# Graph message layer with GRU update and routed feed-forward, eight batches

A Trainium2 kernel in raw Bass, and a series of changes to it. Each change is traced through the code, then its result is given.

The first phase walks eight batches: the vector engine takes moments and normalises, the tensor engine transposes and multiplies values split into a high and a low part, and the scalar engine applies the activations. A GRU-style gate updates the nodes in `xall`, and a rank over `W` picks the rows that gpsimd scatters into `sel`. The second phase loads those rows into `Xs`, runs the feed-forward part per batch and scatters the updated rows into the output. Buffers such as `adjb`, `xn` and `wk` are reused between the phases. Counting semaphores order all engines and transfers, with counts that grow by a fixed number per batch.

## The inputs

The reference program's inputs, by name, type and shape:

~~~text
x: float32 [8, 1024, 128]
adj: float32 [8, 1024, 1024]
L0_gnn_w_se: float32 [3, 128]
L0_gnn_b_se: float32 [3]
L0_gnn_conv1_w: float32 [128, 128, 1]
L0_gnn_bn1_g: float32 [128]
L0_gnn_bn1_b: float32 [128]
L0_gnn_bn1_m: float32 [128]
L0_gnn_bn1_v: float32 [128]
L0_gnn_conv2_w: float32 [128, 128, 17]
L0_gnn_bn2_g: float32 [128]
L0_gnn_bn2_b: float32 [128]
L0_gnn_bn2_m: float32 [128]
L0_gnn_bn2_v: float32 [128]
L0_gnn_w_msg: float32 [128, 128]
L0_gnn_b_msg: float32 [128]
L0_gnn_w_ih: float32 [384, 256]
L0_gnn_b_ih: float32 [384]
L0_gnn_w_hh: float32 [384, 128]
L0_gnn_b_hh: float32 [384]
L0_ffn_attention_mask: float32 [8, 1, 1, 2048]
L0_ffn_wr: float32 [128, 1]
L0_ffn_br: float32 [1]
L0_ffn_w1: float32 [128, 512]
L0_ffn_b1: float32 [512]
L0_ffn_w2: float32 [512, 128]
L0_ffn_b2: float32 [128]
~~~

## The kernel

This version passes the check below. Parts that the changes do not touch are left out, as marked.

~~~python
from contextlib import ExitStack
import numpy as np
import concourse.bass as bass
from concourse import mybir
F32 = mybir.dt.float32
F32R = mybir.dt.float32r
BF16 = mybir.dt.bfloat16
U32, I32 = mybir.dt.uint32, mybir.dt.int32
ALU = mybir.AluOpType
ACT = mybir.ActivationFunctionType
P = 128
B = 8
N = 1024
T = N // P
D = 128
HALF = 512
NH = N // HALF
TH = HALF // P
K2 = 17
PAD = K2 // 2
HID = 4 * D
HT = HID // D
NU = T * NH
S = 3
EPS = 1e-5
KEEP = N // 2 - 1
NE, NA = 2, 4
NX = 4
ROW = 2 * D + 2
R_W, R_AT = 2 * D, 2 * D + 1
NXS = 7
LAG = 3
W_AT = 11
EARLY = {11: 0, 13: 1, 15: 2}
C_ID, C_TRI, C_MASK = 0, P, 2 * P
U_HI, U_LO, U_ONE, V_HI, V_LO, V_ONE = range(6)
N_CONST = 2 * P + 6
def constants():
    c = np.zeros((P, N_CONST), np.float32)
    c[:, C_ID:C_ID + P] = np.eye(P)
    c[:, C_TRI:C_TRI + P] = np.tril(np.ones((P, P)), -1)
    m = c[:, C_MASK:]
    for j in range(2):
        for i in range(S):
            r = S * j + i
            m[0 + r, U_HI] = 1
            m[32 + r, U_LO] = 1
            for q in (0, 32):
                m[q + r, V_HI if j == 0 else V_LO] = -2
            m[64 + r, U_HI if j == 0 else U_LO] = 1
            m[64 + r, V_ONE] = 1
            m[96 + r, U_ONE] = 1
            m[96 + r, V_HI if j == 0 else V_LO] = 1
    return c
(V_G1, V_B1, V_M1, V_V1, V_G2, V_B2, V_M2, V_V2) = range(8)
V_BIH, V_BHH, V_F1, V_F2, V_BR, V_BSE, V_MSG = 8, 11, 14, 18, 19, 20, 21
V_WR = V_MSG + D
N_LOADED = V_WR + D
V_SC1, V_SC2, V_SH1, V_SH2, V_T1, V_T2, V_GB, V_NHB, V_EXP = (
    N_LOADED + k for k in (0, 1, 2, 3, 4, 5, 6, 8, 9))
N_VEC = V_EXP + T
# ... lines 62 to 64 left out
N_W = W_F2 + HID
def rows_of_embedding(a):
    r = np.zeros((P,) + a.shape[1:], a.dtype)
    for q in range(4):
        for j in range(2):
            r[32 * q + S * j:32 * q + S * (j + 1)] = a
    return r
def lay_out(i):
    g = {k.split("_", 1)[1]: np.asarray(v) for k, v in i.items() if k.startswith("L0_")}
    vecs = [g["gnn_bn1_g"], g["gnn_bn1_b"], g["gnn_bn1_m"], g["gnn_bn1_v"],
            g["gnn_bn2_g"], g["gnn_bn2_b"], g["gnn_bn2_m"], g["gnn_bn2_v"],
            *g["gnn_b_ih"].reshape(3, D), *g["gnn_b_hh"].reshape(3, D),
            *g["ffn_b1"].reshape(HT, D), g["ffn_b2"], np.repeat(g["ffn_br"], P),
            rows_of_embedding(g["gnn_b_se"])]
    vec = np.concatenate([np.stack(vecs, 1), np.tile(g["gnn_b_msg"], (P, 1)),
                          np.tile(g["ffn_wr"].T, (P, 1))], 1)
    ih = g["gnn_w_ih"].reshape(3, D, 2, D).transpose(3, 0, 2, 1).reshape(D, 6 * D)
    hh = g["gnn_w_hh"].reshape(3, D, D).transpose(2, 0, 1).reshape(D, 3 * D)
    f2 = g["ffn_w2"].reshape(HT, P, D).transpose(1, 0, 2).reshape(P, HT * D)
    wall = np.concatenate([g["gnn_conv1_w"][:, :, 0].T, rows_of_embedding(g["gnn_w_se"]).T,
                           g["gnn_w_msg"].T, ih, hh, g["ffn_w1"], f2], 1)
    conv2 = g["gnn_conv2_w"].transpose(1, 2, 0).reshape(D, K2 * D)
    return vec, wall, conv2
def build(nc, x, adj, vectors, weights, conv2_w, const, out):
    ctx = ExitStack()
    with ctx:
        def sb(name, shape, dt=F32):
            return ctx.enter_context(nc.sbuf_tensor(name, shape, dt))
        def bank(name):
            return ctx.enter_context(nc.psum_tensor(name, [P, HALF], F32))
        def sem(name):
            return ctx.enter_context(nc.semaphore(name))
        def f32(ap):
            return ap.bitcast(F32)
# ... lines 99 to 101 left out
        def mask(k):
            return cst[:, C_MASK + k:C_MASK + k + 1]
        vec = sb("vec", [P, N_VEC])
        def col(k, n=1):
            return vec[:, k:k + n]
# ... lines 107 to 110 left out
        def weight(at):
            return lambda k: wall[:, k, at:at + D]
        xall = sb("xall", [P, NX, T, D])
        adjb = sb("adjb", [P, T, N])
        xn = sb("xn", [P, T, D])
# ... lines 116 to 119 left out
        ve2 = sb("ve2", [P, T])
        mean2, rstd2 = sb("mean2", [P, B, T]), sb("rstd2", [P, B, T])
        xT = sb("xT", [P, 2, N])
        xTH = sb("xTH", [P, 2, N], F32R)
        xTL = sb("xTL", [P, 2, N], F32R)
        wk = sb("wk", [P, N])
        hH = sb("hH", [P, N + 2 * PAD], F32R)
        hL = sb("hL", [P, N + 2 * PAD], F32R)
        sH = sb("sH", [P, N], F32R)
        sL = sb("sL", [P, N], F32R)
        U = sb("U", [P, N], F32R)
        V = sb("V", [P, N], F32R)
        xcH = sb("xcH", [P, N], F32R)
        xcL = sb("xcL", [P, N], F32R)
        nmH, nmL = sH, sL
        msgF = sb("msgF", [P, T, D])
        tr = sb("tr", [P, NH, HALF])
        tz = sb("tz", [P, NH, HALF])
        ga = sb("ga", [P, NH, HALF])
        gn = sb("gn", [P, NH, HALF])
        E = tr
        A = [tz[:, 0, :], tz[:, 1, :], ga[:, 0, :], ga[:, 1, :]]
        flat = adjb[:, :, :].rearrange("p t n -> p (t n)")
        raw_w, raw_c2 = flat[:, 0:N_W], flat[:, N_W:N_W + K2 * D]
        Xs = flat[:, 0:NXS * TH * ROW].rearrange("p (s c r) -> p s c r", s=NXS, c=TH)
        xflat = xall[:, :, :, :].rearrange("p s t d -> p (s t d)")
        g = [[xflat[:, j * HALF:(j + 1) * HALF] for j in range(HT)],
             [xflat[:, (HT + j) * HALF:(HT + j + 1) * HALF] for j in range(2)] + [xT[:, 0, half_] for half_ in
                                                                                  (slice(0, HALF), slice(HALF, N))]]
        Y = wk[:, :].rearrange("p (q n) -> p q n", q=2)
        O = xn[:, :, :].rearrange("p (q c) d -> p q c d", q=2)
        gH = [[t[:, half_] for t in (a, c) for half_ in (slice(0, HALF), slice(HALF, N))]
              for a, c in ((U, V), (xcH, xcL))]
        gL = [[t[:, half_] for t in (a, c) for half_ in (slice(0, HALF), slice(HALF, N))]
              for a, c in ((hH, hL), (sH, sL))]
        R = sb("R", [P, 2, T, ROW])
        W = sb("W", [P, N])
        junk = sb("junk", [P, 2, N + P], BF16)
        acc = sb("acc", [P, 3, T])
        wv = sb("wv", [P, T])
        ridx = sb("ridx", [P, 2, T], U32)
        sel = [nc.dram_tensor(f"sel{b}", (HALF, ROW), F32).ap() for b in range(B)]
        N_PARAM = 9
        D0, D1 = bank("D0"), bank("D1")
        M0, M1 = bank("M0"), bank("M1")
        N0, N1 = bank("N0"), bank("N1")
        C0, C1 = bank("C0"), bank("C1")
        Db, Mb, Nb, Cb = (D0, D1), (M0, M1), (N0, N1), (C0, C1)
        w_in, c2_in, cst_in = sem("w_in"), sem("c2_in"), sem("cst_in")
        vec_in = sem("vec_in")
        x_in = [sem("x_in0"), sem("x_in1")]
        x0_in = sem("x0_in")
        adj_in = sem("adj_in")
# ... lines 173 to 189 left out
        q1_ok, q2_ok, d_ok, e_ok, o_ok = (sem("q1_ok"), sem("q2_ok"), sem("d_ok"), sem("e_ok"),
                                          sem("o_ok"))
        back_ps, x1_ok = sem("back_ps"), sem("x1_ok")
        xn2_ok, base_ok, row_id, prod_ok, dot_ok, w_ok = (
            sem("xn2_ok"), sem("base_ok"), sem("row_id"), sem("prod_ok"), sem("dot_ok"), sem("w_ok"))
# ... lines 195 to 197 left out
        base_out = [sem("base_out0"), sem("base_out1")]
        sel_in = [sem(f"sel_in{k}") for k in range(NXS)]
        t_ps, xsH_ok, xsL_ok = sem("t_ps"), sem("xsH_ok"), sem("xsL_ok")
        f1_ps, g_ok, gH_ok, gL_ok = sem("f1_ps"), sem("g_ok"), sem("gH_ok"), sem("gL_ok")
        y_ps, y_ok, yb_ps, O_ok = sem("y_ps"), sem("y_ok"), sem("yb_ps"), sem("O_ok")
        out_done = [sem("out_done0"), sem("out_done1")]
        def wait(eng, s, b, per, k):
            v = b * per + k
            if not isinstance(v, int) or v > 0:
                eng.wait_ge(s, v)
        block = ctx.enter_context(nc.Block())
        def over_batches(eng, step):
            for b in range(B):
                step(b, b % 2, b == 0, b == B - 1)
        def tile(h, k):
            return slice(h * HALF + k * P, h * HALF + (k + 1) * P)
        def half(h):
            return slice(h * HALF, (h + 1) * HALF)
        x_v = x.rearrange("b (t p) d -> b p t d", p=P)
        adj_v = adj.rearrange("b (t p) m -> b p t m", p=P)
        out_v = out.rearrange("b (t p) d -> b p t d", p=P)
        out_rows = out.rearrange("b n d -> (b n) d")
        def scattered(q, b):
            wait_sel, wait_base = 16 * T * (b // 2), 16 * (b // 2)
            return (sel_out[q], wait_sel), (base_out[q], wait_base)
        PIECES = [(raw_w[:, 0:W_IH], wall[:, :, 0:W_IH]), (raw_c2, wc2[:, :, :]),
                  (raw_w[:, W_IH:], wall[:, :, W_IH:])]
        @block.sync
        def _(sp):
            def load_x(b):
                if b > 1:
                    sp.wait_ge(x_in[b % 2], 16 * (b // 2))
                sp.dma_start(xall[:, b % NX, :, :], x_v[b]).then_inc(x_in[b % 2], 16)
            def load_adj(b):
                if b == 0:
                    sp.wait_ge(wL_ok, len(PIECES))
                else:
                    sp.wait_ge(k_ps, NU * b)
                sp.dma_start(adjb[:, :, :], adj_v[b]).then_inc(adj_in, 16)
            def store_base(b):
                sp.wait_ge(base_ok, b + 1)
                if b > 1:
                    sp.wait_ge(base_out[b % 2], 16 * (b // 2))
                sp.dma_start(out_v[b], R[:, b % 2, :, D:2 * D]).then_inc(base_out[b % 2], 16)
            def load_sel(b):
                sp.wait_ge(sel_out[b % 2], 16 * T * (b // 2 + 1))
                if b >= NXS:
                    o_ = b - NXS
                    sp.wait_ge(out_done[o_ % 2], 16 * TH * (o_ // 2 + 1))
                sp.dma_start(Xs[:, b % NXS, :, :], sel[b].rearrange("(c p) r -> p c r", p=P)).then_inc(
                    sel_in[b % NXS], 16)
            for h, landed in ((0, x0_in), (1, x_in[0])):
                hs = slice(h * TH, (h + 1) * TH)
                sp.dma_start(xall[:, 0, hs, :], x_v[0][:, hs]).then_inc(landed, 16)
            sp.dma_start(cst[:, :], const).then_inc(cst_in, 16)
            sp.dma_start(vec[:, 0:N_LOADED], vectors).then_inc(vec_in, 16)
# ... lines 254 to 276 left out
        def _(pool):
            nc.gpsimd.memset(col(V_EXP, T), -0.5).then_inc(prep_pool, 1)
            pool.wait_ge(prep_pool, 1)
            def inv_std(b):
                wait(pool, agg, b, 1, 1)
                nc.gpsimd.tensor_tensor(rstd[:, :], ve[:, :], col(V_EXP, T), ALU.pow).then_inc(rstd_ok, 1)
            def inv_std2(b):
                wait(pool, agg2, b, 1, 1)
                nc.gpsimd.tensor_tensor(rstd2[:, b, :], ve2[:, :], col(V_EXP, T), ALU.pow).then_inc(rstd2_ok, 1)
# ... lines 286 to 291 left out
            def row_numbers(b, q):
                for s_, v in scattered(q, b):
                    if v > 0:
                        pool.wait_ge(s_, v)
                nc.gpsimd.iota(R[:, q, :, R_AT:R_AT + 1].bitcast(I32), [[P, T], [1, 1]], base=b * N,
                               channel_multiplier=1).then_inc(row_id, 1)
            def base_rows(b, q):
                pool.wait_ge(xn2_ok, b + 1)
                nc.gpsimd.tensor_tensor(R[:, q, :, D:2 * D], xall[:, b % NX, :, :], R[:, q, :, 0:D],
                                        ALU.add).then_inc(base_ok, 1)
            def rows_by_rank(b, q):
                pool.wait_ge(ridx_ok, b + 1)
                pool.wait_ge(base_ok, b + 1)
                pool.wait_ge(row_id, b + 1)
                pool.wait_ge(w_ok, b + 1)
                for t in range(T):
                    nc.gpsimd.indirect_dma_start(
                        sel[b], bass.IndirectOffsetOnAxis(ap=ridx[:, q, t:t + 1], axis=0),
                        R[:, q, t, :], None, bounds_check=HALF - 1,
                        oob_is_err=False).then_inc(sel_out[q], 16)
            def rows_home(b, p):
                pool.wait_ge(base_out[p], 16 * (b // 2 + 1))
                for c in range(TH):
                    n = P if c < TH - 1 else KEEP - (TH - 1) * P
                    pool.wait_ge(O_ok, TH * b + c + 1)
                    at = Xs[0:n, b % NXS, c, R_AT:R_AT + 1].bitcast(U32)
                    nc.gpsimd.indirect_dma_start(
                        out_rows, bass.IndirectOffsetOnAxis(ap=at, axis=0), O[0:n, p, c, :], None,
                        bounds_check=B * N - 1, oob_is_err=False).then_inc(out_done[p], 16)
            def step(b, q, first, last):
                if not last:
                    inv_std(b + 1)
                if not first:
                    inv_std2(b - 1)
                    if b > 1:
                        rows_by_rank(b - 2, q)
                    row_numbers(b - 1, 1 - q)
                    base_rows(b - 1, 1 - q)
            over_batches(pool, step)
            def ffn_step(b, q, first, last):
                if first:
                    inv_std2(B - 1)
                    row_numbers(B - 1, 1)
                    base_rows(B - 1, 1)
                rows_home(b, q)
                if first:
                    rows_by_rank(B - 2, 0)
                if b == TH - 1:
                    rows_by_rank(B - 1, 1)
            over_batches(pool, ffn_step)
        @block.scalar
        def _(act):
            def relu_conv1(b, q):
                for h in range(NH):
                    wait(act, c1_ps, b, NH, h + 1)
                    if h == 0:
                        wait(act, xcL_ok, b - 1, NH, NH)
                    nc.scalar.activation(wk[:, half(h)], Db[h][:, :], ACT.Relu, bias=col(V_SH1),
                                         scale=col(V_SC1)).then_inc(h_ok, 1)
                    if h == 0:
                        wait(act, c2_ps, b - 1, NH, NH)
                    nc.scalar.activation(hH[:, PAD + h * HALF:PAD + (h + 1) * HALF], Db[h][:, :], ACT.Relu,
                                         bias=col(V_SH1), scale=col(V_SC1)).then_inc(hH_ok, 1)
            def embed(b):
# ... lines 356 to 363 left out
                for h in range(NH):
                    wait(act, s_ok, b, 2 * NH, 2 * h + 2)
                    nc.scalar.activation(sH[:, half(h)], wk[:, half(h)], ACT.Copy).then_inc(sH_ok, 1)
                for h in range(NH):
                    hs = half(h)
# ... lines 369 to 373 left out
            def relu_msg(b):
                for h in range(NH):
                    wait(act, mb_ok, b, NH, h + 1)
                    m = msgF[:, h * TH:(h + 1) * TH, :]
                    nc.scalar.activation(m, m, ACT.Relu).then_inc(msg_ok, 1)
            def bn2(b, h):
                wait(act, c2_ps, b, NH, h + 1)
                wait(act, sL_ok, b, NH, NH)
                nc.scalar.activation(wk[:, half(h)], Cb[h][:, :], ACT.Identity, bias=col(V_SH2),
                                     scale=col(V_SC2)).then_inc(c2_ok, 1)
            def conv_hi(b, h):
                wait(act, pre_ok, b, NH, h + 1)
                nc.scalar.activation(xcH[:, half(h)], wk[:, half(h)], ACT.Relu).then_inc(xcH_ok, 1)
            def row_of_weights(b, h, bank_):
                wait(act, wt_ps, b, NH, h + 1)
                nc.scalar.activation(W[:, half(h)], bank_[:, :], ACT.Copy).then_inc(W_ok, 1)
            def exps(b):
                for u in range(NU):
# ... lines 392 to 401 left out
                    if b > 0 and u in (W_AT + 1, W_AT + 2):
                        row_of_weights(b - 1, u - W_AT - 1, Cb[u - W_AT - 1])
            def copy_xT(b, q):
                for h in range(NH):
                    wait(act, xT_ps, b, NH, h + 1)
                    if h == 0:
                        wait(act, d_ok, b - 2, NH, NH)
                    nc.scalar.activation(xT[:, q, half(h)], Db[h][:, :], ACT.Copy).then_inc(xT_ok, 1)
                    nc.scalar.activation(xTH[:, q, half(h)], Db[h][:, :], ACT.Copy).then_inc(xTH_ok, 1)
            def hi_of_nmp(b):
                for h in range(NH):
                    wait(act, nm_ps, b, NU, NU - NH + h + 1)
                    nc.scalar.activation(nmH[:, half(h)], Nb[h][:, :], ACT.Copy).then_inc(nmH_ok, 1)
            def gates(b, h):
                r, z, nh = (M0, M1, D1) if h == 0 else (C0, C1, N1)
                wait(act, gate_ps, b, 8, 4 * h + 1)
                wait(act, o_ok, b - 1, NH, h + 1)
                nc.scalar.activation(ga[:, h, :], nh[:, :], ACT.Identity, bias=col(V_NHB),
                                     scale=0.5).then_inc(ga_ok, 1)
                wait(act, gate_ps, b, 8, 4 * h + 2)
                nc.scalar.activation(tr[:, h, :], r[:, :], ACT.Tanh, bias=col(V_GB), scale=0.5).then_inc(tr_ok, 1)
                wait(act, gate_ps, b, 8, 4 * h + 3)
                nc.scalar.activation(tz[:, h, :], z[:, :], ACT.Tanh, bias=col(V_GB + 1), scale=0.5).then_inc(tz_ok, 1)
            def candidate(b, h):
                wait(act, q2_ok, b, NH, h + 1)
                wait(act, back_ps, b - 1, NH, NH)
                nc.scalar.activation(gn[:, h, :], ga[:, h, :], ACT.Tanh, bias=col(V_BIH + 2)).then_inc(gn_ok, 1)
            nc.scalar.preload_act_table(ACT.Exp)
            act.wait_ge(w_in, 16)
            for n, (raw, dst) in enumerate(PIECES):
                if n == 1:
                    copy_xT(0, 0)
                    act.wait_ge(c2_in, 16)
                nc.scalar.activation(dst[:, 0], raw, ACT.Copy).then_inc(wH_ok, 1)
            act.wait_ge(prep_dve, N_PARAM)
            def step(b, q, first, last):
                relu_conv1(b, q)
                if not first:
                    candidate(b - 1, 1)
                embed(b)
                relu_msg(b)
                bn2(b, 0)
                exps(b)
                if not last:
                    copy_xT(b + 1, 1 - q)
                hi_of_nmp(b)
                gates(b, 0)
                candidate(b, 0)
                gates(b, 1)
            over_batches(act, step)
            def hi_of_sel(b, p):
                wait(act, t_ps, b, 1, 1)
                nc.scalar.activation(xTH[:, 0, half(p)], Db[p][:, :], ACT.Copy).then_inc(xsH_ok, 1)
            def gelu(b, p, j):
                wait(act, f1_ps, b, HT, j + 1)
                wait(act, gL_ok, b - 2, HT, j + 1)
                nc.scalar.activation(g[p][j], Cb[j % 2][:, :], ACT.Gelu_apprx_tanh,
                                     bias=col(V_F1 + j)).then_inc(g_ok, 1)
            def hi_of_gelu(b, p, j):
                wait(act, g_ok, b, HT, j + 1)
                wait(act, y_ps, b - 2, 1, 1)
                nc.scalar.activation(gH[p][j], g[p][j], ACT.Copy).then_inc(gH_ok, 1)
            def update(b, p):
                wait(act, y_ps, b, 1, 1)
                wait(act, yb_ps, b - 2, 1, 1)
                nc.scalar.activation(Y[:, p, :], Nb[p][:, :], ACT.Identity, bias=col(V_F2)).then_inc(y_ok, 1)
            def ffn_step(b, q, first, last):
                if first:
                    hi_of_sel(0, 0)
                for j in range(HT):
                    gelu(b, q, j)
                    if first and j == 0:
                        candidate(B - 1, 1)
                    if j > 0:
                        hi_of_gelu(b, q, j - 1)
                    elif not first:
                        hi_of_gelu(b - 1, 1 - q, HT - 1)
                    if j == 1 and not last:
                        hi_of_sel(b + 1, 1 - q)
                    if j == 1 and not first:
                        update(b - 1, 1 - q)
                    if b == 1 and j == 3:
                        row_of_weights(B - 1, 0, M1)
                    if b == 2 and j == 1:
                        row_of_weights(B - 1, 1, M1)
            over_batches(act, ffn_step)
            hi_of_gelu(B - 1, 1, HT - 1)
            update(B - 1, 1)
        @block.vector
        def _(dve):
            TS, TT, STT = nc.vector.tensor_scalar, nc.vector.tensor_tensor, nc.vector.scalar_tensor_tensor
            def moments(b, mean, ve, stats, mom1, mom2, agg):
                for t in range(T):
                    if isinstance(b, int) and b == 0 and stats is stats1 and t % TH == 0:
                        dve.wait_ge((x0_in, x_in[0])[t // TH], 16)
                    nc.vector.bn_stats(st[:, t, :], xall[:, b % NX, t, :]).then_inc(stats, 1)
                (me, mo), (ve_, vo) = ((st[:, :, k], st[:, :, k + 3]) for k in (1, 2))
                wait(dve, stats, b, T, T)
                TT(msum[:, :], me, mo, ALU.add)
                TT(mdif[:, :], me, mo, ALU.subtract)
                TS(vsum[:, :], ve_, 1.0 / D, EPS, ALU.mult, ALU.add).then_inc(mom1, 1)
                wait(dve, mom1, b, 1, 1)
                TS(mean, msum[:, :], 0.5, None, ALU.mult)
                STT(mdif[:, :], mdif[:, :], 0.25, mdif[:, :], ALU.mult, ALU.mult)
                STT(vsum[:, :], vo, 1.0 / D, vsum[:, :], ALU.mult, ALU.add).then_inc(mom2, 1)
                wait(dve, mom2, b, 1, 1)
                TT(ve, vsum[:, :], mdif[:, :], ALU.add).then_inc(agg, 1)
            def moments1(b):
                moments(b, mean[:, :], ve[:, :], stats1, mom1, mom2, agg)
            def moments2(b):
                wait(dve, x1_ok, b, NH, NH)
                moments(b, mean2[:, b, :], ve2[:, :], st2, mo21, mo22, agg2)
            def normalise(b):
                wait(dve, rstd_ok, b, 1, 1)
                for t in range(T):
                    i = TS(xn[:, t, :], xall[:, b % NX, t, :], mean[:, t:t + 1], rstd[:, t:t + 1],
                           ALU.subtract, ALU.mult)
                    if t % TH == TH - 1:
                        i.then_inc(xn_ok, 1)
            moments1(0)
            normalise(0)
            dve.wait_ge(vec_in, 16)
            dve.wait_ge(prep_pool, 5)
            n_dve = 0
            def small(ins, chained=True):
                nonlocal n_dve
                ins.then_inc(prep_dve, 1)
                n_dve += 1
                if chained:
                    dve.wait_ge(prep_dve, n_dve)
            small(TT(col(V_SC1), col(V_G1), col(V_T1), ALU.mult), False)
            small(TT(col(V_SC2), col(V_G2), col(V_T2), ALU.mult))
            small(TT(col(V_T1), col(V_M1), col(V_SC1), ALU.mult), False)
            small(TT(col(V_T2), col(V_M2), col(V_SC2), ALU.mult))
            small(TT(col(V_SH1), col(V_B1), col(V_T1), ALU.subtract), False)
            small(TT(col(V_SH2), col(V_B2), col(V_T2), ALU.subtract), False)
            small(TT(col(V_GB, 2), col(V_BIH, 2), col(V_BHH, 2), ALU.add))
            small(TS(col(V_GB, 2), col(V_GB, 2), 0.5, None, ALU.mult), False)
            small(TS(col(V_NHB), col(V_BHH + 2), 0.5, None, ALU.mult), False)
            assert n_dve == N_PARAM
            def lo_of_weights(n):
                raw, dst = PIECES[n]
                dve.wait_ge(wH_ok, n + 1)
                TT(dst[:, 1], raw, f32(dst[:, 0]), ALU.subtract).then_inc(wL_ok, 1)
            lo_of_weights(0)
            def zero_pads():
                nc.vector.memset(acc[:, 0, 0:1], 0.0)
                for hb in (hH, hL):
                    nc.vector.memset(f32(hb[:, 0:PAD]), 0.0)
                    i = nc.vector.memset(f32(hb[:, PAD + N:]), 0.0)
                i.then_inc(prep_dve, 1)
            zero_pads()
            def lo_of_xT(b, q):
                for h in range(NH):
                    wait(dve, xT_ok, b, NH, h + 1)
                    wait(dve, xTH_ok, b, NH, h + 1)
                    TT(xTL[:, q, half(h)], xT[:, q, half(h)], f32(xTH[:, q, half(h)]),
                       ALU.subtract).then_inc(xTL_ok, 1)
            def lo_of_h(b):
                for h in range(NH):
                    hs = slice(PAD + h * HALF, PAD + (h + 1) * HALF)
                    wait(dve, h_ok, b, NH, h + 1)
                    wait(dve, hH_ok, b, NH, h + 1)
                    TT(hL[:, hs], wk[:, half(h)], f32(hH[:, hs]), ALU.subtract).then_inc(hL_ok, 1)
            def new_gate(b, h):
                ni = D0 if h == 0 else N0
                wait(dve, tr_ok, b, NH, h + 1)
                STT(ga[:, h, :], tr[:, h, :], 1.0, ga[:, h, :], ALU.add, ALU.mult).then_inc(q1_ok, 1)
                wait(dve, q1_ok, b, NH, h + 1)
                wait(dve, gate_ps, b, 8, 4 * h + 4)
                TT(ga[:, h, :], ga[:, h, :], ni[:, :], ALU.add).then_inc(q2_ok, 1)
            def blend(b, h, q):
                wait(dve, gn_ok, b, NH, h + 1)
                TT(ga[:, h, :], xT[:, q, half(h)], gn[:, h, :], ALU.subtract).then_inc(d_ok, 1)
                wait(dve, d_ok, b, NH, h + 1)
                wait(dve, tz_ok, b, NH, h + 1)
                STT(ga[:, h, :], tz[:, h, :], 1.0, ga[:, h, :], ALU.add, ALU.mult).then_inc(e_ok, 1)
                wait(dve, e_ok, b, NH, h + 1)
                STT(gn[:, h, :], ga[:, h, :], 0.5, gn[:, h, :], ALU.mult, ALU.add).then_inc(o_ok, 1)
            def add_msg_bias(b):
                for h in range(NH):
                    wait(dve, m_ps, b, NH, h + 1)
                    if h == 0:
                        wait(dve, nm_ps, b - 1, NU, NU)
                    TT(msgF[:, h * TH:(h + 1) * TH, :], Db[h][:, :].rearrange("p (t d) -> p t d", t=TH),
                       bmsg.unsqueeze(1).broadcast_to([P, TH, D]), ALU.add).then_inc(mb_ok, 1)
            def distance_operands(b):
                for h in range(NH):
                    hs = half(h)
                    wait(dve, sH_ok, b, NH, h + 1)
                    TT(sL[:, hs], wk[:, hs], f32(sH[:, hs]), ALU.subtract).then_inc(sL_ok, 1)
                for h in range(NH):
                    hs = half(h)
# ... lines 595 to 598 left out
            def state_to_nodes(b, bank_):
                for h in range(NH):
                    wait(dve, back_ps, b, NH, h + 1)
                    xs = xall[:, b % NX, h * TH:(h + 1) * TH, :]
                    TT(xs, xs, bank_[h][:, :].rearrange("p (t d) -> p t d", t=TH), ALU.add).then_inc(x1_ok, 1)
            def conv_pre(b, h, q):
                hs = half(h)
                wait(dve, c2_ok, b, NH, h + 1)
                TT(wk[:, hs], wk[:, hs], xT[:, q, hs], ALU.add).then_inc(pre_ok, 1)
            def conv_lo(b, h):
                hs = half(h)
                wait(dve, xcH_ok, b, NH, h + 1)
                STT(xcL[:, hs], wk[:, hs], 0.0, f32(xcH[:, hs]), ALU.max, ALU.subtract).then_inc(xcL_ok, 1)
            def weigh(b, u):
                wait(dve, exp_ok, b, NU, u + 1)
                wait(dve, k_ps, b, NU, u + 1)
                wait(dve, nm_ps, b, NU, u + 1 - NA)
                TT(A[u % NA], E[:, u % NE, :], Mb[u % NH][:, :], ALU.mult).then_inc(A_ok, 1)
            def lo_of_nmp(b):
                for h in range(NH):
                    wait(dve, nmH_ok, b, NH, h + 1)
                    TT(nmL[:, half(h)], Nb[h][:, :], f32(nmH[:, half(h)]), ALU.subtract).then_inc(nmL_ok, 1)
            def normalise2(b, q, ts):
                if ts[0] == 0:
                    wait(dve, rstd2_ok, b, 1, 1)
                    wait(dve, x1_ok, b, NH, NH)
                    for s_, v in scattered(q, b):
                        if v > 0:
                            dve.wait_ge(s_, v)
                for t in ts:
                    i = TS(R[:, q, t, 0:D], xall[:, b % NX, t, :], mean2[:, b, t:t + 1],
                           rstd2[:, b, t:t + 1], ALU.subtract, ALU.mult)
                if ts[-1] == T - 1:
                    i.then_inc(xn2_ok, 1)
            def products(b, q, h):
                wait(dve, xn2_ok, b, 1, 1)
                ts = slice(h * TH, (h + 1) * TH)
                TT(W[:, half(h)].rearrange("p (t d) -> p t d", t=TH), R[:, q, ts, 0:D],
                   wr.unsqueeze(1).broadcast_to([P, TH, D]), ALU.mult).then_inc(prod_ok, 1)
            def node_weights(b, q):
                wait(dve, prod_ok, b, NH, NH)
                nc.vector.tensor_reduce(wv[:, :], W[:, :].rearrange("p (t d) -> p t d", t=T), mybir.AxisListType.X,
                                        ALU.add).then_inc(dot_ok, 1)
                wait(dve, dot_ok, b, 1, 1)
                TS(R[:, q, :, R_W], wv[:, :], col(V_BR), None, ALU.add).then_inc(w_ok, 1)
            def rank(b, q, t):
# ... lines 645 to 649 left out
                else:
                    TS(junk[:, k, 0:t * P], W[:, 0:t * P], w, None, ALU.is_ge, ALU.add,
                       accum_out=acc[:, 0, t:t + 1])
                TS(junk[:, k, t * P:N], W[:, t * P:], w, None, ALU.is_gt, ALU.add, accum_out=acc[:, 1, t:t + 1])
                i = STT(junk[:, k, N:], W[:, t * P:(t + 1) * P], w, tril, ALU.is_equal, ALU.mult,
                        accum_out=acc[:, 2, t:t + 1])
                i.then_inc(rank_ok, 1)
            def indices(b, q):
                wait(dve, rank_ok, b, T, T)
                TT(acc[:, 1, :], acc[:, 1, :], acc[:, 2, :], ALU.add).then_inc(sum_ok, 1)
                wait(dve, sum_ok, b, 1, 1)
                if b > 1:
                    dve.wait_ge(sel_out[q], 16 * T * (b // 2))
                TT(ridx[:, q, :], acc[:, 0, :], acc[:, 1, :], ALU.add).then_inc(ridx_ok, 1)
            lo_of_xT(0, 0)
            lo_of_weights(1)
            def step(b, q, first, last):
                lo_of_h(b)
                if not first:
                    new_gate(b - 1, 1)
                add_msg_bias(b)
                if first:
                    lo_of_weights(2)
                else:
                    blend(b - 1, 1, 1 - q)
                distance_operands(b)
                if b > 1:
                    for t in (5, 6, 7):
                        rank(b - 2, q, t)
                    indices(b - 2, q)
                if not last:
                    dve.wait_ge(x_in[1 - q], (b + q) * 8 + 16)
                    moments1(b + 1)
                if not first:
                    state_to_nodes(b - 1, Nb)
                if not last:
                    normalise(b + 1)
                if not first:
                    moments2(b - 1)
                conv_pre(b, 0, q)
                for u in range(NU):
                    weigh(b, u)
                    if u == 4:
                        conv_lo(b, 0)
                    if u == 6:
                        conv_pre(b, 1, q)
                    if u == 9:
                        conv_lo(b, 1)
                    if not first:
                        if u < 4:
                            normalise2(b - 1, 1 - q, (2 * u, 2 * u + 1))
                        if u == 5:
                            products(b - 1, 1 - q, 0)
                        if u == 7:
                            products(b - 1, 1 - q, 1)
                        if u == 8:
                            node_weights(b - 1, 1 - q)
                        if u == NU - 1:
                            rank(b - 1, 1 - q, 0)
                lo_of_nmp(b)
                if not last:
                    lo_of_xT(b + 1, 1 - q)
                if not first:
                    rank(b - 1, 1 - q, 1)
                    rank(b - 1, 1 - q, 2)
                new_gate(b, 0)
                if not first:
                    rank(b - 1, 1 - q, 3)
                blend(b, 0, q)
                if not first:
                    rank(b - 1, 1 - q, 4)
            over_batches(dve, step)
            def lo_of_sel(b, p):
                wait(dve, xsH_ok, b, 1, 1)
                TT(xTL[:, 0, half(p)], Db[p][:, :], f32(xTH[:, 0, half(p)]), ALU.subtract).then_inc(xsL_ok, 1)
            def lo_of_gelu(b, p, j):
                wait(dve, gH_ok, b, HT, j + 1)
                wait(dve, y_ps, b - 2, 1, 1)
                TT(gL[p][j], g[p][j], f32(gH[p][j]), ALU.subtract).then_inc(gL_ok, 1)
            def updated_rows(b, p):
                wait(dve, yb_ps, b, 1, 1)
                if b > 1:
                    dve.wait_ge(out_done[p], 16 * TH * (b // 2))
                for c in range(TH):
                    xs = Xs[:, b % NXS, c, :]
                    STT(O[:, p, c, :], M0[:, c * P:(c + 1) * P], xs[:, R_W:R_W + 1], xs[:, D:2 * D], ALU.mult,
                        ALU.add).then_inc(O_ok, 1)
            def last_routing(k):
                if k == 0:
                    state_to_nodes(B - 1, (M1, N1))
                if k == 1:
                    moments2(B - 1)
                if k == 2:
                    rank(B - 2, 0, 5)
                    rank(B - 2, 0, 6)
                if k == 3:
                    rank(B - 2, 0, 7)
                    indices(B - 2, 0)
                if k == 4:
                    normalise2(B - 1, 1, tuple(range(T)))
                if k == 5:
                    products(B - 1, 1, 0)
                    products(B - 1, 1, 1)
# ... lines 753 to 755 left out
                if k == 10 + T:
                    indices(B - 1, 1)
            def ffn_step(b, q, first, last):
                if first:
                    new_gate(B - 1, 1)
                    lo_of_sel(0, 0)
                    blend(B - 1, 1, 1)
                for j in range(HT):
                    lo_of_gelu(b, q, j)
                    if j == 1 and not last:
                        lo_of_sel(b + 1, 1 - q)
                    if j == 2 and not first:
                        updated_rows(b - 1, 1 - q)
                    last_routing(HT * b + j)
            over_batches(dve, ffn_step)
            updated_rows(B - 1, 1)
        @block.tensor
        def _(pe):
            MM, TR = nc.tensor.matmul, nc.tensor.transpose
            def three(out_, wgt, hi, lo, start, stop):
                MM(out_, wgt(0), hi, start=start, stop=False)
                MM(out_, wgt(0), lo, start=False, stop=False)
                return MM(out_, wgt(1), hi, start=False, stop=stop)
            def nodes_to_features(b):
                for h in range(NH):
                    wait(pe, xn_ok, b, NH, h + 1)
                    for k in range(TH):
                        i = TR(Db[h][:, k * P:(k + 1) * P], xn[:, h * TH + k, :], ident)
                    i.then_inc(xT_ps, 1)
            def conv1(b, q):
                wait(pe, q2_ok, b - 1, NH, 1)
                for h in range(NH):
                    wait(pe, xTL_ok, b, NH, h + 1)
                    three(Db[h][:, :], weight(W_C1), xTH[:, q, half(h)], xTL[:, q, half(h)],
                          True, True).then_inc(c1_ps, 1)
            def embedding(b, q):
                wait(pe, tz_ok, b - 1, NH, 1)
                for h in range(NH):
                    three(Mb[h][:, :], weight(W_SE), xTH[:, q, half(h)], xTL[:, q, half(h)],
                          True, True).then_inc(s_ps, 1)
# ... lines 796 to 818 left out
            def state_back(b, bank_):
                for h in range(NH):
                    wait(pe, o_ok, b, NH, NH)
                    for k in range(TH):
                        i = TR(bank_[h][:, k * P:(k + 1) * P], gn[:, h, k * P:(k + 1) * P], ident)
                    i.then_inc(back_ps, 1)
            def row_of_weights(b, q, h, bank_):
                wait(pe, w_ok, b, 1, 1)
                for k in range(TH):
                    w = R[:, q, h * TH + k, R_W:R_W + 1]
                    i = TR(bank_[:, k * P:(k + 1) * P], w.broadcast_to([P, P]), ident)
                i.then_inc(wt_ps, 1)
# ... lines 831 to 845 left out
            def adjacency(b, q, last):
                wait(pe, x1_ok, b - 1, NH, NH)
                for u in range(LAG, NU + LAG):
                    if u < NU:
# ... lines 850 to 861 left out
            def gru(b, h, q):
                r, z, ni, nh = (M0, M1, D0, D1) if h == 0 else (C0, C1, N0, N1)
                hs = half(h)
                X = (xTH[:, q, hs], xTL[:, q, hs])
                XC = (xcH[:, hs], xcL[:, hs])
                NM = (nmH[:, hs], nmL[:, hs])
                def wi(gate, part):
                    return weight(W_IH + (2 * gate + part) * D)
                def wh(gate):
                    return weight(W_HH + gate * D)
# ... lines 872 to 900 left out
            pe.wait_ge(wL_ok, 1)
            def step(b, q, first, last):
                conv1(b, q)
                embedding(b, q)
# ... lines 905 to 913 left out
            def sel_to_features(b, p):
                pe.wait_ge(sel_in[b % NXS], 16 * (b // NXS + 1))
                if b == 0:
                    pe.wait_ge(q2_ok, NH * (B - 1) + 1)
                if b == 1:
                    pe.wait_ge(ga_ok, NH * (B - 1) + 1)
                for c in range(TH):
                    i = TR(Db[p][:, c * P:(c + 1) * P], Xs[:, b % NXS, c, 0:D], ident)
                i.then_inc(t_ps, 1)
            def up(b, p, j):
                wait(pe, xsL_ok, b, 1, 1)
                wait(pe, g_ok, b, HT, j - 1)
                if b == 0 and j < 2:
                    pe.wait_ge((tr_ok, tz_ok)[j], NH * B)
                three(Cb[j % 2][:, :], weight(W_F1 + j * D), xTH[:, 0, half(p)], xTL[:, 0, half(p)],
                      True, True).then_inc(f1_ps, 1)
            def down(b, p, j):
                wait(pe, gL_ok, b, HT, j + 1)
                if j == 0:
                    if b == 0:
                        pe.wait_ge(q2_ok, NH * B)
                    if b == 1:
                        pe.wait_ge(x1_ok, NH * B)
                    wait(pe, y_ok, b - 2, 1, 1)
                i = three(Nb[p][:, :], weight(W_F2 + j * D), gH[p][j], gL[p][j], j == 0, j == HT - 1)
                if j == HT - 1:
                    i.then_inc(y_ps, 1)
            def update_back(b, p):
                if b == 0:
                    pe.wait_ge(tr_ok, NH * (B - 1) + 1)
                wait(pe, O_ok, b, TH, 0)
                wait(pe, y_ok, b, 1, 1)
                for c in range(TH):
                    i = TR(M0[:, c * P:(c + 1) * P], Y[:, p, c * P:(c + 1) * P], ident)
                i.then_inc(yb_ps, 1)
            def ffn_step(b, q, first, last):
                if first:
                    sel_to_features(0, 0)
# ... lines 952 to 956 left out
                for j in range(HT):
# ... lines 958 to 966 left out
                    if b == 1 and j == 2:
                        pe.wait_ge(x1_ok, NH * B)
                        row_of_weights(B - 1, 1, 0, M1)
                    if b == 2 and j == 0:
# ... lines 971 to 974 left out
def kernel(**inputs):
# ... lines 976 to 982 left out
    for name, a in given.items():
        a = np.ascontiguousarray(a)
        arrays[f"in_{name}"] = a
        args.append(nc.dram_tensor(f"in_{name}", a.shape, mybir.dt.from_np(a.dtype), kind="ExternalInput").ap())
    args.append(nc.dram_tensor("out_0", (B, N, D), F32, kind="ExternalOutput").ap())
# ... lines 988 to 991 left out
~~~

## The check

Each version is built for the chip and then run in the instruction-level simulator with its race detector on. The run must end, and the outputs must be finite and agree with the reference within bounds. A version can fail by a data race (a PSUM bank conflict among them), a semaphore race, a deadlock, NaN or inf, wrong values, a read of memory that it has not written, or a refusal by the build. The simulator fills memory that was never written with NaN and refuses most reads of bytes that still belong to an earlier tile.

## Change 1, to the kernel above

This one passes the check and is taken as given; some later changes start from it.

~~~diff
--- before.py
+++ after.py
@@ -28,7 +28,7 @@
 NX = 4
 ROW = 2 * D + 2
 R_W, R_AT = 2 * D, 2 * D + 1
-NXS = 7
+NXS = 3
 LAG = 3
 W_AT = 11
 EARLY = {11: 0, 13: 1, 15: 2}
@@ -141,11 +141,9 @@
         A = [tz[:, 0, :], tz[:, 1, :], ga[:, 0, :], ga[:, 1, :]]
         flat = adjb[:, :, :].rearrange("p t n -> p (t n)")
         raw_w, raw_c2 = flat[:, 0:N_W], flat[:, N_W:N_W + K2 * D]
-        Xs = flat[:, 0:NXS * TH * ROW].rearrange("p (s c r) -> p s c r", s=NXS, c=TH)
-        xflat = xall[:, :, :, :].rearrange("p s t d -> p (s t d)")
-        g = [[xflat[:, j * HALF:(j + 1) * HALF] for j in range(HT)],
-             [xflat[:, (HT + j) * HALF:(HT + j + 1) * HALF] for j in range(2)] + [xT[:, 0, half_] for half_ in
-                                                                                  (slice(0, HALF), slice(HALF, N))]]
+        g = flat[:, 0:2 * HT * HALF].rearrange("p (q j n) -> p q j n", q=2, j=HT)
+        o = 2 * HT * HALF
+        Xs = flat[:, o:o + NXS * TH * ROW].rearrange("p (s c r) -> p s c r", s=NXS, c=TH)
         Y = wk[:, :].rearrange("p (q n) -> p q n", q=2)
         O = xn[:, :, :].rearrange("p (q c) d -> p q c d", q=2)
         gH = [[t[:, half_] for t in (a, c) for half_ in (slice(0, HALF), slice(HALF, N))]
@@ -455,12 +453,12 @@
             def gelu(b, p, j):
                 wait(act, f1_ps, b, HT, j + 1)
                 wait(act, gL_ok, b - 2, HT, j + 1)
-                nc.scalar.activation(g[p][j], Cb[j % 2][:, :], ACT.Gelu_apprx_tanh,
+                nc.scalar.activation(g[:, p, j, :], Cb[j % 2][:, :], ACT.Gelu_apprx_tanh,
                                      bias=col(V_F1 + j)).then_inc(g_ok, 1)
             def hi_of_gelu(b, p, j):
                 wait(act, g_ok, b, HT, j + 1)
                 wait(act, y_ps, b - 2, 1, 1)
-                nc.scalar.activation(gH[p][j], g[p][j], ACT.Copy).then_inc(gH_ok, 1)
+                nc.scalar.activation(gH[p][j], g[:, p, j, :], ACT.Copy).then_inc(gH_ok, 1)
             def update(b, p):
                 wait(act, y_ps, b, 1, 1)
                 wait(act, yb_ps, b - 2, 1, 1)
@@ -725,7 +723,7 @@
             def lo_of_gelu(b, p, j):
                 wait(dve, gH_ok, b, HT, j + 1)
                 wait(dve, y_ps, b - 2, 1, 1)
-                TT(gL[p][j], g[p][j], f32(gH[p][j]), ALU.subtract).then_inc(gL_ok, 1)
+                TT(gL[p][j], g[:, p, j, :], f32(gH[p][j]), ALU.subtract).then_inc(gL_ok, 1)
             def updated_rows(b, p):
                 wait(dve, yb_ps, b, 1, 1)
                 if b > 1:
~~~

## Change 2, to the kernel above

~~~diff
--- before.py
+++ after.py
@@ -545,7 +545,6 @@
                 TT(dst[:, 1], raw, f32(dst[:, 0]), ALU.subtract).then_inc(wL_ok, 1)
             lo_of_weights(0)
             def zero_pads():
-                nc.vector.memset(acc[:, 0, 0:1], 0.0)
                 for hb in (hH, hL):
                     nc.vector.memset(f32(hb[:, 0:PAD]), 0.0)
                     i = nc.vector.memset(f32(hb[:, PAD + N:]), 0.0)
~~~

The change removes the memset of `acc[:, 0, 0:1]` from `zero_pads` and leaves the memsets of the pads of `hH` and `hL`. Two things are to be checked: whether `prep_dve` still reaches every count that is waited for, and whether column 0 of `acc[:, 0, :]` is written by some other instruction before `indices` reads it.

The removed memset carried no `then_inc`. The nine `small` calls raise `prep_dve` to 9, which `N_PARAM` and the scalar engine's wait ask for, and the last pad memset of `zero_pads` raises it to 10. The highest chained wait inside `small` is 7. All these counts stay as they were, so no engine is held.

`acc` has three rows of `T` = 8 columns. In `rank`, row 0 is filled by `accum_out=acc[:, 0, t:t + 1]` over `W[:, 0:t * P]`, which counts against the tiles in front of tile `t`. For `t` = 1 to 7 that range holds 128 to 896 elements. For `t` = 0 it would be `W[:, 0:0]`, with nothing to accumulate, and the memset had laid down that constant zero once for all batches.

In `step` 2, `indices(0, 0)` runs `TT(ridx[:, q, :], acc[:, 0, :], acc[:, 1, :], ALU.add)` over all eight columns. Column 0 of row 0 has never been written by then. On a chip, tile 0 would likewise get its scatter indices from leftover bytes.

Verdict: it reads memory that it has not written, or goes out of bounds.

Result: the version read memory that it had not written, or went out of bounds.

~~~text
RuntimeError: Attempt to read data for sbuf tensor acc (id: 43) accessed memory that's partially uninitialized
~~~

## Change 3, on top of change 1

~~~diff
--- before.py
+++ after.py
@@ -680,10 +680,9 @@
                     moments1(b + 1)
                 if not first:
                     state_to_nodes(b - 1, Nb)
+                    moments2(b - 1)
                 if not last:
                     normalise(b + 1)
-                if not first:
-                    moments2(b - 1)
                 conv_pre(b, 0, q)
                 for u in range(NU):
                     weigh(b, u)
~~~

The change moves `moments2(b - 1)` ahead of `normalise(b + 1)`, directly behind `state_to_nodes(b - 1, Nb)`, in the vector engine's `step`. Two things are to be checked: whether `moments1(b + 1)` is done with `st`, `msum`, `mdif` and `vsum` before `moments2` overwrites them, and whether the later `normalise(b + 1)` leaves the waits on `rstd_ok` and `xn_ok` free of a cycle.

Both calls run `moments`, so they share `st`, `msum`, `mdif` and `vsum`. In `moments1(b + 1)` the last reader of `st` raises `mom2`, which is awaited before `TT(ve, vsum[:, :], mdif[:, :], ALU.add)`. Behind that come `state_to_nodes`, eight `bn_stats` and a wait on `st2`, before the other three are rewritten. The count on `st2` is raised by instructions that follow that `TT` in the vector engine's queue, which the Trainium skill's PSUM page calls strict FIFO, so the old values are read in time. `mean` and `ve` are separate from `mean2` and `ve2`. The previous `ve2` is free because `normalise2(b - 2, ...)` awaited `rstd2_ok` one step earlier.

On gpsimd, `inv_std(b + 1)` needs `agg` from `moments1(b + 1)` and is queued ahead of `inv_std2(b - 1)`. `moments2` waits on `x1_ok`, `st2`, `mo21` and `mo22`, each raised by vector instructions in front of the wait. The outside condition `back_ps` of `state_to_nodes` already preceded `normalise(b + 1)`. `rstd_ok` and `xn_ok` therefore gain no new dependency on another engine, and no circle can close.

Verdict: it passes the check.

Result: the version passed the check.

## Change 4, on top of change 1

~~~diff
--- before.py
+++ after.py
@@ -507,7 +507,6 @@
             def moments1(b):
                 moments(b, mean[:, :], ve[:, :], stats1, mom1, mom2, agg)
             def moments2(b):
-                wait(dve, x1_ok, b, NH, NH)
                 moments(b, mean2[:, b, :], ve2[:, :], st2, mo21, mo22, agg2)
             def normalise(b):
                 wait(dve, rstd_ok, b, 1, 1)
~~~

The change removes the wait on `x1_ok` at the head of `moments2`, so its `bn_stats` instructions follow the engine's earlier work without that wait. Two things are to be checked: whether another wait orders the writes of `xall` by `state_to_nodes` before those reads in `step`, and whether the same holds where no `normalise` stands between, in the last `step` and in `last_routing`.

In `step` 1 the vector queue holds `moments1(2)`, `state_to_nodes(0, Nb)`, `normalise(2)` and `moments2(0)`. `state_to_nodes` writes `xall` slot 0 in two halves, each raising `x1_ok`. The wait left in between is `rstd_ok` at 3 in `normalise(2)`. It comes from `inv_std(2)` on gpsimd, which waited for `agg` at 3, raised by the last instruction of `moments1(2)`. That instruction stands directly in front of the first half's write, so the wait proves everything up to it and not the write. The first `bn_stats` of `moments2(0)` then reads slot 0, tile 0, with no semaphore behind the write.

In the last `step` `normalise` is absent, and `moments2(6)` directly follows `state_to_nodes(6, Nb)`. The `last_routing` pair comes later still, so `step` 1 is met first.

The Trainium skill's VectorE page says that the drain does not make such a read safe. In its measurements one intervening vector instruction removed the stale read, and nine stand between the first half's write and that read, so that harm is not what breaks; the race detector's demand for a semaphore is.

Verdict: it fails with a data race.

Result: the version failed with a data race.

~~~text
RaceCondition: Single-core race (core 0)
READ(xall) without proper synchronization with prior op WRITE(xall) which is DVE instruction #135, but this READ is only synchronized with DVE instructions through #134.
Prior Instruction I-2035 : DVE TensorTensor wait:S[back_ps]>=1 out=[dt.float32@xall_set:[[4096, 128], [1, 512]]] in=[dt.float32@xall_set:[[4096, 128], [1, 512]], dt.float32@N0_set:[[512, 128], [1, 512]]] op=AluOpType.add  update:S[x1_ok]++1
Current Instruction I-2047 : DVE BNStats out=[dt.float32@st_set:[[48, 128], [1, 6]]] in=[dt.float32@xall_set:[[4096, 128], [1, 128]]]  update:S[st2]++1
~~~
